# A change to a kernel

A Trainium2 kernel in raw Bass. Each change is traced through the code before it is run; then its result is given, and at the end why.

## The inputs

From the reference program:

~~~python
kernel_name = 'mk_xattn_seq_d2_seqx_r4_15ef7e'
~~~

The reference program's inputs, by name, type and shape:

~~~text
x: float32 [2, 512, 512]
ctx_2048: float32 [2, 1024, 512]
mask_Bx1xSxS2_ff0: float32 [2, 1, 512, 1024]
L0_xattn_Wq: float32 [512, 512]
L0_xattn_bq: float32 [512]
L0_xattn_Wk: float32 [512, 128]
L0_xattn_bk: float32 [128]
L0_xattn_Wv: float32 [512, 128]
L0_xattn_bv: float32 [128]
L0_xattn_Wo: float32 [512, 512]
L0_xattn_bo: float32 [512]
L0_xattn_gamma: float32 [512]
L0_xattn_beta: float32 [512]
L1_xattn_ln1_scale: float32 [512]
L1_xattn_ln1_offset: float32 [512]
L1_xattn_wq1: float32 [512, 2048]
L1_xattn_bq1: float32 [2048]
L1_xattn_wk1: float32 [512, 2048]
L1_xattn_bk1: float32 [2048]
L1_xattn_wv1: float32 [512, 2048]
L1_xattn_bv1: float32 [2048]
L1_xattn_wo1: float32 [2048, 512]
L1_xattn_bo1: float32 [512]
L1_xattn_bias_k1: float32 [1, 1, 16, 128]
L1_xattn_bias_v1: float32 [1, 1, 16, 128]
L1_xattn_ln2_scale: float32 [512]
L1_xattn_ln2_offset: float32 [512]
L1_xattn_wq2: float32 [512, 2048]
L1_xattn_bq2: float32 [2048]
L1_xattn_wk2: float32 [512, 2048]
L1_xattn_bk2: float32 [2048]
L1_xattn_wv2: float32 [512, 2048]
L1_xattn_bv2: float32 [2048]
L1_xattn_wo2: float32 [2048, 512]
L1_xattn_bo2: float32 [512]
L1_xattn_bias_k2: float32 [1, 1, 16, 128]
L1_xattn_bias_v2: float32 [1, 1, 16, 128]
L1_xattn_ln_mlp_scale: float32 [512]
L1_xattn_ln_mlp_offset: float32 [512]
L1_xattn_w_fc1: float32 [512, 2048]
L1_xattn_b_fc1: float32 [2048]
L1_xattn_w_fc2: float32 [2048, 512]
L1_xattn_b_fc2: float32 [512]
~~~

## The kernel

This version passes the check below. Parts that the changes do not touch are left out, as marked.

~~~python
from contextlib import ExitStack
import numpy as np
import concourse.bass as bass
from concourse import mybir
F32 = mybir.dt.float32
F32R = mybir.dt.float32r
BF16 = mybir.dt.bfloat16
F16 = mybir.dt.float16
ALU = mybir.AluOpType
ACT = mybir.ActivationFunctionType
AX = mybir.AxisListType
P = 128
B, L, S, D = 2, 512, 1024, 512
CT, LT, ST = D // P, L // P, S // P
KVH, GROUPS, HD = 8, 4, 16
NH0 = KVH * GROUPS
LAYERS, HEADS, KD = 2, 16, 128
PAIRS = HEADS // 2
F = 2048
FPAIRS = F // 256
SCALE0 = HD ** -0.5
SCALE1 = KD ** -0.5
EPS0, EPS1 = 1e-6, 1e-5
LOG_P_TOP = float(np.log(4096.0))
Q_ORDER = (0, 0, 1, 1, 0, 2)
K_ORDER = (0, 1, 0, 1, 2, 0)
STACK = HD * len(Q_ORDER)
# ... lines 28 to 47 stand in the diff
TURNS = 2 + LAYERS
TURN_ORDER = (2, 3, 0, 1)
PASSES = ((0, 0), (0, 1), (1, 0))
def build(nc, d):
    with ExitStack() as ctx:
        sems = {}
        def sem(name):
            sems[name] = ctx.enter_context(nc.semaphore(name))
            return sems[name]
        start = (nc.sbuf_base + 31) // 32 * 32
        at = [start]
        def sb(name, shape, dt, n=1):
# ... lines 60 to 66 left out
        hT = sb("hT", [P, CT, L], F32R, 2)
        x_res = sb("x_res", [P, LT, D], F32)
# ... lines 69 to 71 left out
        stg_o = sb("stg_o", [P, 2, D], F32)
# ... lines 73 to 82 left out
        region = at[0]
        q_stack = sb("q_stack", [STACK, NH0, L], BF16)
# ... lines 85 to 96 stand in the diff
        p16 = [sb(f"p16_{i}", [P, ST, P], F16, 2) for i in range(2)]
        end0 = at[0]
# ... lines 99 to 116 stand in the diff
        proj = sb("proj", [P, 512], F32, 2)
        projected_at = at[0]
# ... lines 119 to 122 left out
        turned_at = at[0]
        pT = [sb(f"pT{i}_", [P, ST, 256], F32R, 2) for i in range(2)]
        cT = sb("cT", [P, 2, L], F32R, 2)
# ... lines 126 to 135 left out
        r = sb("r", [P, STEPS], F32)
        ends.append(at[0])
# ... lines 138 to 143 stand in the diff
        assert at[0] <= turned_at
        assert max(ends) <= nc.sbuf_usable_end, (max(ends), nc.sbuf_usable_end)
        ps_s = [ctx.enter_context(nc.psum_tensor(f"ps_s{i}", [P, S], F32)) for i in range(2)]
        ps_t = [ctx.enter_context(nc.psum_tensor(f"ps_t{i}", [P, 512], F32)) for i in range(2)]
        ps_m = [ctx.enter_context(nc.psum_tensor(f"ps_m{i}", [P, 512], F32)) for i in range(2)]
# ... lines 149 to 152 left out
        mask_in, row_in, rows0_in = sem("mask_in"), sem("row_in"), sem("rows0_in")
        qk_in, v_in, o_in, bv_in = sem("qk_in"), sem("v_in"), sem("o_in"), sem("bv_in")
# ... lines 155 to 157 left out
        in_hi, in_lo, kv_lo = sem("in_hi"), sem("in_lo"), sem("kv_lo")
        qk_hi, qk_lo = sem("qk_hi"), sem("qk_lo")
        v_hi, v_lo = sem("v_hi"), sem("v_lo")
        o_hi, o_lo = sem("o_hi"), sem("o_lo")
        bank_filled = sem("bank_filled")
        bank_free = sem("bank_free")
        part_done = sem("part_done")
        v3_done = sem("v3_done")
        s0_filled, raw0_done, max0_done, exp0_done = sem("s0_filled"), sem("raw0_done"), sem("max0_done"), sem("exp0_done")
# ... lines 167 to 173 stand in the diff
        col_done = sem("col_done")
        proj_hi, proj_lo = sem("proj_hi"), sem("proj_lo")
        s_filled, raw_done, nm_done, exp_done = sem("s_filled"), sem("raw_done"), sem("nm_done"), sem("exp_done")
# ... lines 177 to 180 left out
        out_ready, batch_done = sem("out_ready"), sem("batch_done")
# ... lines 182 to 186 left out
        def k_half(h, i):
            return [x[:, i * 512:(i + 1) * 512] for x in kT[h]]
        def q_all(h):
            return [x[:] for x in qT[h]]
        def v_tiles(i):
            return [x[:, 2 * i:2 * i + 2, :] for x in v]
# ... lines 193 to 195 left out
        def _(sp):
# ... lines 197 to 199 left out
            def apart():
                sp.sem_inc(apart_sp, 1)
# ... lines 202 to 204 left out
            def load_qk(use, src):
                sp.wait_ge(qk_lo, 2 * use + 2)
                sp.dma_start(stg_qk[:], src).then_inc(qk_in, 16)
            def load_v(use, src):
                sp.wait_ge(v_lo, use + 1)
                sp.dma_start(stg_v[:], src).then_inc(v_in, 16)
            def load_o(use, src):
                sp.wait_ge(o_lo, use + 1)
                sp.dma_start(stg_o[:], src).then_inc(o_in, 16)
# ... lines 214 to 225 stand in the diff
                sp.dma_start(stg_o[:], d["rows0"].partition_broadcast(P)).then_inc(rows0_in, 16)
                load_qk(b * QK_B + 1, d["w0o"])
                for i in range(6):
                    sp.wait_ge(part_done, b * 6 + i + 1)
                    scr = scr_k[i, :, :, :] if i < 2 else scr_q[i - 2, :, :, :]
# ... lines 231 to 239 stand in the diff
                        dst = (k_stack[rows_j, :, i * 512:(i + 1) * 512] if i < 2 else
# ... lines 241 to 267 stand in the diff
                    sp.wait_ge(out_ready, b * LT + lt + 1)
# ... lines 269 to 274 stand in the diff
            pool.wait_ge(const_made, 1)
# ... lines 276 to 284 left out
            def lo_qk(use, slot):
                pool.wait_ge(qk_hi, 2 * use + slot + 1)
                flat = [w[:, slot].rearrange("p c n -> p (c n)") for w in wa]
                lo(flat[1], stg_qk[:, slot, :], flat[0]).then_inc(qk_lo, 1)
            def lo_v(use):
                pool.wait_ge(v_hi, use + 1)
                flat = [w[:, 2].rearrange("p c n -> p (c n)") for w in wa]
                lo(flat[1], stg_v[:], flat[0]).then_inc(v_lo, 1)
# ... lines 293 to 308 left out
            with pool.Fori(0, B) as b:
                pool.wait_ge(in_hi, b * (CT + 2) + 1)
                lo(w0kv[1][:], st_kv[:], w0kv[0][:]).then_inc(kv_lo, 1)
                lo_w0(b * QK_B, w0q)
# ... lines 313 to 321 stand in the diff
                        if len(dst[1].shape) == 3:
                            x = x.rearrange("p (s n) -> p s n", s=2)
                        lo(dst[1], x, dst[0]).then_inc(proj_lo, 1)
                    def lo_c(j):
# ... lines 326 to 351 stand in the diff
                        lo_proj(F_Q0, q_all(0))
                        lo_o(b * O_B + f)
# ... lines 354 to 363 left out
                        lo_proj(F_V[1], v_tiles(1))
                        lo_qk(b * QK_B + 4 + f, 0)
# ... lines 366 to 376 stand in the diff
                lo_o(b * O_B + V_B)
                for j in range(FPAIRS // 2):
                    more = j < FPAIRS // 2 - 1
# ... lines 380 to 386 left out
        def _(act):
# ... lines 388 to 392 left out
            def split_qk(use, slot):
                act.wait_ge(qk_in, 16 * (use + 1))
                copy(wa[0][:, slot].rearrange("p c n -> p (c n)"), stg_qk[:, slot, :]).then_inc(qk_hi, 1)
            def split_v(use):
                act.wait_ge(v_in, 16 * (use + 1))
                copy(wa[0][:, 2].rearrange("p c n -> p (c n)"), stg_v[:]).then_inc(v_hi, 1)
# ... lines 399 to 401 left out
            def root(k):
                act.wait_ge(var_done, k + 1)
                nc.scalar.activation(lnv[:, 1, :], lnv[:, 0, :], ACT.Sqrt).then_inc(sqrt_done, 1)
# ... lines 405 to 408 left out
            with act.Fori(0, B) as b:
# ... lines 410 to 413 left out
                    copy(ctxT[0][:, c, :], st_ctx[:, c, :]).then_inc(in_hi, 1)
# ... lines 415 to 420 stand in the diff
                    nc.scalar.activation(p0[t % 2][:], sm[t % 2][:], ACT.Exp,
                                         bias=nm0[1][:, t % 2:t % 2 + 1]).then_inc(exp0_done, 1)
# ... lines 423 to 439 left out
                    step0(t, t + 2 < STEPS0)
# ... lines 441 to 451 stand in the diff
                        if len(dst[0].shape) == 3:
# ... lines 453 to 467 left out
                    def c_halves(n, j):
                        act.wait_ge(bank_filled, n0 + n + 1)
                        copy(pextb[j % 2][:], ps_m[n % 2][:, 256:512]).then_inc(px_copied, 1)
# ... lines 471 to 493 stand in the diff
                    split_qk(b * QK_B + 3 + f0, 0)
                    turned(1)
# ... lines 496 to 505 stand in the diff
                            if t % 2 == 0:
                                c_halves(PV[t // 2 - 1], t // 2 - 1)
# ... lines 508 to 517 left out
                            if t == 7:
                                hi_proj(K1[0], F_K1[0], k_half(1, 0))
                                hi_proj(K1[1], F_K1[1], k_half(1, 1))
                            if t >= STEPS:
# ... lines 522 to 539 stand in the diff
                def gelu(fp):
                    act.wait_ge(g_lo, (b * FPAIRS + fp) * 2 + 2)
# ... lines 542 to 562 left out
        def _(pe):
            def passes(out, lhs, rhs, n_tiles, start=True, stop=True):
                for c in range(n_tiles):
                    for i, (x, y) in enumerate(PASSES):
                        mm = nc.tensor.matmul(out, lhs(x, c), rhs(y, c), start=start and c == 0 and i == 0,
                                              stop=stop and c == n_tiles - 1 and i == 2)
                return mm
            def free(n):
                pe.wait_ge(bank_free, n + 1)
# ... lines 572 to 580 left out
            def apart():
                pe.sem_inc(apart_pe, 1)
            pe.wait_ge(const_made, 2)
            pe.sem_inc(pv0_done, 2)
            with pe.Fori(0, B) as b:
# ... lines 586 to 661 left out
                n0 = nb + U_PROJ0
                pe.wait_ge(a0_done, KVH * LT * (b + 1))
                turn(b * TURNS, a0)
# ... lines 665 to 674 stand in the diff
                               lambda q, c: src[q][:, c, tokens], CT).then_inc(bank_filled, 1)
                    def project_k(n, h, i):
                        project(n, 1, h, ctxT, slice(i * 512, (i + 1) * 512))
                    def project_q(n, h):
                        project(n, 0, h, hT, slice(0, L))
                    def project_v(n, i):
                        free(n0 + n)
                        for s in range(2):
                            st = 2 * i + s
                            mm = passes(ps_m[n % 2][:, s * 256:(s + 1) * 256],
# ... lines 685 to 687 left out
                    def projected(k):
                        pe.wait_ge(proj_lo, F0 + k + 3)
# ... lines 690 to 705 left out
                    def turned(t):
                        pe.wait_ge(exp_done, T + t + 1)
                        for q in range(2):
                            pe.wait_ge(t_lo, 2 * (T + t) + q + 1)
                            for s in range(4):
                                st = 4 * q + s
                                mm = nc.tensor.transpose(ps_t[q][:, s * P:(s + 1) * P],
                                                         p[t % 2][:, st * P:(st + 1) * P], ident[:])
                            mm.then_inc(t_filled, 1)
                    def values(n, j):
# ... lines 716 to 720 left out
                                                pext[:, t:t + 1].to_broadcast([P, P]), ident[:])
# ... lines 722 to 766 stand in the diff
                        pe.wait_ge(qk_lo, 2 * (b * QK_B + 3 + f) + 4)
# ... lines 768 to 772 left out
                        scores(6)
# ... lines 774 to 788 stand in the diff
                        project_k(K1[0], 1, 0)
# ... lines 790 to 794 left out
                        pe.wait_ge(v_lo, b * V_B + f + 3)
# ... lines 796 to 827 stand in the diff
                def hidden(fp):
                    slot = fp % 2
                    pe.wait_ge(qk_lo, 2 * (b * QK_B + 2 + V_B + fp // 2) + slot + 3)
# ... lines 831 to 850 left out
        def _(dve):
            step = [0, 0]
            def link(ins):
                step[1] += 1
                ins.then_inc(dve_step, 1)
                dve.wait_ge(dve_step, step[0] + step[1])
            def apart():
                dve.sem_inc(apart_dve, 1)
            def section(start, count=None):
                if count is not None:
                    assert step[1] == count, (step[1], count)
                step[0], step[1] = start, 0
# ... lines 863 to 886 left out
            def normal(out, lt):
                return nc.vector.tensor_scalar(out[:, lt, :], x_res[:, lt, :], mean_var[:, lt, 0:1],
                                               lnv[:, 4, lt:lt + 1], sub, ALU.mult)
# ... lines 890 to 905 left out
            with dve.Fori(0, B) as b:
# ... lines 907 to 1006 left out
                n0 = nb + U_PROJ0
                for i, c in enumerate(TURN_ORDER):
                    dve.wait_ge(h_hi, CT * (b * TURNS) + i + 1)
# ... lines 1010 to 1031 stand in the diff
                        dve.wait_ge(bank_filled, n0 + n + 1)
                        dve.wait_ge(proj_lo, F0 + k + 1)
                        nc.vector.tensor_scalar(proj[k % 2][:], ps_m[n % 2][:], column(kind, h), None, ALU.add)\
                            .then_inc(bank_free, 1)
                    def add_bv(n, k):
# ... lines 1037 to 1047 left out
                    def extra_logits(n, h):
                        dve.wait_ge(bank_filled, n0 + n + 1)
                        src = ps_m[n % 2][:, 0:2 * LT].rearrange("p (l x) -> p l x", x=2)
                        nc.vector.tensor_reduce(lb[:, h, :], src, AX.X, ALU.add)
                        nc.vector.tensor_reduce(nlb[:, h, :], src, AX.X, ALU.add, negate=True).then_inc(bank_free, 1)
# ... lines 1053 to 1077 left out
                    def denominators(h):
                        hs = slice(h * LT, (h + 1) * LT)
                        dve.wait_ge(exp_done, T + (h + 1) * LT)
# ... lines 1081 to 1136 stand in the diff
                                at_cols = at_next
                            if t == 2:
# ... lines 1139 to 1141 left out
                            if t == 3:
# ... lines 1143 to 1152 stand in the diff
                                add_column(K1[0], F_K1[0], 1, 1)
# ... lines 1154 to 1181 stand in the diff
                norm(b * TURNS + 3, EPS1, lambda: None)
# ... lines 1183 to 1197 left out
DVE_NORM = 2 + 5
DVE_PROJ0 = 6 * 4 + 4 * 4
DVE_OUT0 = DVE_NORM + 3
DVE_B = DVE_PROJ0 + DVE_OUT0 + (LAYERS + 1) * DVE_NORM
# ... lines 1202 to 1214 left out
        "w0o": tiles(i["L0_xattn_Wo"]).reshape(P, 2, CT * 256),
# ... lines 1216 to 1246 left out
~~~

## The check

Each version is built for the chip and then run in the instruction-level simulator with its race detector on. The run must end, and the outputs must be finite and agree with the reference within bounds. A version can fail by a data race, a semaphore race, a deadlock, NaN or inf, wrong values, a read of memory that it has not written, or a refusal by the build. The simulator fills memory that was never written with NaN and refuses most reads of bytes that still belong to an earlier tile. The race detector takes semaphore waits and drains, with what follows from them, as order. Queue order serves between TensorE's matmuls and transposes, except in the row-tile case below; on another engine it does not order a compute instruction's write after an earlier compute instruction's read, whatever the distance. It also counts as data races, when nothing orders them, two engines on one PSUM bank and 32-partition quadrant, reads included; two matmuls from different row tiles of one tiling mode into one bank and quadrant; and two Pool instructions in which different Q7 cores both read or both write the same 16 partitions, the cores being counted from each operand's start partition. A wait on an engine's compute instruction covers its earlier compute instructions. Most reads of SBUF or PSUM bytes last written under another tensor's name are refused, padding included.

## Change 1, to the kernel above

~~~diff
--- before.py
+++ after.py
@@ -28,20 +28,21 @@
 VW = 64
 STEPS0 = LT * GROUPS
 STEPS = 2 * LT
-PRO_K0, PRO_K1, PRO_V, PRO_Q0, PRO_EX0, PRO_Q1, PRO_EX1 = 0, 2, (4, 5, 7, 10), 6, 8, 9, 11
-PV = (0, 3, 10, 15)
-Q0, K0, EX0, OUT0, Q1, K1, EX1, V, OUT1 = 1, (2, 4), 5, 6, 11, (12, 13), 14, (16, 17, 18, 19), 20
-LAST_PV, LAST_OUT0, LAST_OUT1 = (0, 1, 6, 7), 2, 8
-U_PRO, U_PAIR, U_LAST = 12, 24, 12
-U_PROJ0, U_OUT0 = 10, LT
-U_L0 = U_PROJ0 + U_OUT0
-U_LAYER = U_PRO + (PAIRS - 1) * U_PAIR + U_LAST
-U_MLP = 2 * FPAIRS
-U_B = U_L0 + LAYERS * U_LAYER + U_MLP
-FP_K0, FP_K1, FP_V, FP_Q0, FP_Q1 = (0, 1), (2, 3), (4, 5, 7, 9), 6, 8
+T_OUT, T_K0, T_K1, T_V, T_START = 0, (4, 5), (6, 7), (8, 9, 10), 11
+S_Q0, S_EX0, S_Q1, S_V3, S_EX1, U_START = range(6)
+PV = (0, 3, 9, 15)
+Q0, K0, EX0, OUT0, Q1 = 1, (2, 4), 5, (6, 7, 8, 10), 11
+K1, EX1, V, OUT1 = (12, 13), 14, (16, 17, 20, 22), (18, 19, 21, 23)
+L_PV, L_K0, L_OUT0, L_K1 = (0, 3, 7, 10), (1, 2), (4, 5, 6, 8), (9, 11)
+L_OUT1, L_V, L_START = (12, 13, 14, 15), (16, 17, 18), 19
+E_PV, E_OUT0, E_OUT1 = (0, 1, 5, 7), (2, 3, 4, 6), (8, 9, 10, 11)
+U_PROJ0, U_TAIL, U_PAIR, U_LAST, U_MLP = 10, T_START + U_START, 24, L_START + U_START, 2 * FPAIRS
+U_LOOP = [U_PROJ0 + U_TAIL + y * ((PAIRS - 1) * U_PAIR + U_LAST) for y in range(LAYERS)]
+U_END = [u + (PAIRS - 1) * U_PAIR for u in U_LOOP]
+U_B = U_END[-1] + 12 + U_MLP
 F_Q0, F_K0, F_Q1, F_K1, F_V = 0, (1, 2), 3, (4, 5), (6, 7, 8, 9)
+FS_K0, FS_K1, FS_V, FS_Q0, FS_Q1 = (0, 1), (2, 3), (4, 5, 6, 9), 7, 8
 F_PAIR = 10
-F_LAYER = PAIRS * F_PAIR
 QK_B = 2 + LAYERS * PAIRS + FPAIRS // 2
 V_B = LAYERS * PAIRS
 O_B = LAYERS * PAIRS + FPAIRS
@@ -85,12 +86,6 @@
         k_stack = sb("k_stack", [STACK, KVH, S], BF16)
         v3 = sb("v3", [P, ST, KVH, VW], BF16)
         mask = sb("mask", [P, LT, S], F32)
-        w0o = sb("w0o", [P, CT, D], F32R, 2)
-        parts_at = at[0]
-        a0 = sb("a0", [P, LT, D], F32)
-        nm0 = sb("nm0", [P, 2], F32, 2)
-        red0 = sb("red0", [P, GROUPS, HD], F32)
-        rden0 = sb("rden0", [P, GROUPS], F32)
         loop0 = at[0]
         sm = sb("sm", [P, S], F32, 2)
         p0 = sb("p0", [P, S], F32, 2)
@@ -99,18 +94,23 @@
         at[0] = loop0
         w0q = sb("w0q", [P, CT, D], F32R, 2)
         w0kv = sb("w0kv", [P, CT, 256], F32R, 2)
-        end0 = max(end0, at[0])
-        at[0] = end0
+        assert at[0] <= end0
+        at[0] = inputs_at = end0
+        w0o = sb("w0o", [P, CT, D], F32R, 2)
+        parts_at = at[0]
+        a0 = sb("a0", [P, LT, D], F32)
+        nm0 = sb("nm0", [P, 2], F32, 2)
+        red0 = sb("red0", [P, GROUPS, HD], F32)
+        rden0 = sb("rden0", [P, GROUPS], F32)
+        tmp0 = sb("tmp0", [P, 512], F32, 2)
+        ends = [at[0]]
         at[0] = parts_at
         parts = sb("parts", [P, 3, 512], BF16, 2)
-        at[0] = region
+        at[0] = inputs_at
         st_ctx = sb("st_ctx", [P, CT, S], F32)
         st_x = sb("st_x", [P, CT, L], F32)
         st_kv = sb("st_kv", [P, CT, 256], F32)
-        assert at[0] - region <= NH0 * L * 2
-        at[0] = end0
-        tmp0 = sb("tmp0", [P, 512], F32, 2)
-        ends = [at[0]]
+        ends.append(at[0])
         at[0] = region
         wa = sb("wa", [P, 3, CT, 256], F32R, 2)
         wo = sb("wo", [P, 2, D], F32R, 2)
@@ -138,6 +138,7 @@
         at[0] = turned_at
         h_tok = sb("h_tok", [P, LT, D], F32)
         h_fea = sb("h_fea", [P, CT, L], F32)
+        print("layout", region, projected_at - region, turned_at - region, at[0] - region, inputs_at - region, ends[0]-region, ends[1]-region,ends[2]-region, nc.sbuf_usable_end-region)
         at[0] = projected_at
         g = sb("g", [P, L], F32, 2)
         gT = [[sb(f"gT{k}{i}_", [P, L], F32R, 2) for i in range(2)] for k in range(2)]
@@ -167,7 +168,6 @@
         t0_filled, t0_hi, t0_lo = sem("t0_filled"), sem("t0_hi"), sem("t0_lo")
         pv0_done, pv0_free = sem("pv0_done"), sem("pv0_free")
         a0_done = sem("a0_done")
-        l0_done = sem("l0_done")
         row_added = sem("row_added")
         var_done, sqrt_done, ln_done = sem("var_done"), sem("sqrt_done"), sem("ln_done")
         turn_filled, h_done, h_hi, h_lo = sem("turn_filled"), sem("h_done"), sem("h_hi"), sem("h_lo")
@@ -214,12 +214,13 @@
             def load_bv(k, f):
                 sp.wait_ge(proj_lo, 2 + F_PAIR * k)
                 sp.dma_start(bv_row[:], d["bv"][f, :].partition_broadcast(P)).then_inc(bv_in, 16)
-            with sp.Fori(0, B) as b:
-                sp.wait_ge(batch_done, b + 1)
+            def inputs(b):
                 sp.dma_start(st_kv[:], d["w0kv"]).then_inc(kv_in, 16)
                 sp.dma_start(st_ctx[:], d["ctxT"][b, :, :, :]).then_inc(ctx_in, 16)
                 sp.dma_start(st_x[:], d["xT"][b, :, :, :]).then_inc(x_in, 16)
                 load_qk(b * QK_B, d["w0q"])
+            def batch(b, last):
+                sp.wait_ge(batch_done, b + 1)
                 sp.dma_start(mask[:], d["mask"][b, :, :, :]).then_inc(mask_in, 16)
                 sp.dma_start(x_res[:], d["x"][b, :, :, :]).then_inc(xres_in, 16)
                 load_row(b * TURNS, 0)
@@ -231,9 +232,6 @@
                     sp.dma_start(scr, parts[i % 2][:]).then_inc(scr_out, 16)
                     sp.wait_ge(scr_out, 16 * (b * 6 + i + 1))
                     apart()
-                    if i == 2:
-                        sp.wait_ge(in_lo, (b + 1) * (CT + 1))
-                        sp.wait_ge(kv_lo, b + 1)
                     for j in range(len(Q_ORDER)):
                         part = (K_ORDER if i < 2 else Q_ORDER)[j]
                         rows_j = slice(HD * j, HD * j + HD)
@@ -241,27 +239,28 @@
                                q_stack[rows_j, (i - 2) * 8:(i - 1) * 8, :])
                         src = scr[:, part, :].rearrange("(a e) n -> e a n", e=HD)
                         sp.dma_start(dst, src).then_inc(stack_in, 16)
+                def pair_loads(f, o=True):
+                    load_v(b * V_B + f, d["wv"][f, :, :])
+                    load_bv(b * V_B + f, f)
+                    load_qk(b * QK_B + 3 + f, d["wqk"][f + 1, :, :, :])
                 load_qk(b * QK_B + 2, d["wqk"][0, :, :, :])
-                sp.wait_ge(l0_done, b + 1)
-                apart()
-                with sp.Fori(0, LAYERS) as y:
+                for y in range(LAYERS):
+                    pair_loads(y * PAIRS)
                     load_row(b * TURNS + 1 + y, y + 1)
-                    f0 = y * PAIRS
-                    load_v(b * V_B + f0, d["wv"][f0, :, :])
-                    load_bv(b * V_B + f0, f0)
-                    load_qk(b * QK_B + 3 + f0, d["wqk"][f0 + 1, :, :, :])
                     with sp.Fori(0, PAIRS - 1) as pr:
-                        f = f0 + pr
+                        f = y * PAIRS + pr
                         load_o(b * O_B + f, d["wo"][f, :, :, :])
-                        load_v(b * V_B + f + 1, d["wv"][f + 1, :, :])
-                        load_bv(b * V_B + f + 1, f + 1)
-                        load_qk(b * QK_B + 4 + f, d["wqk"][f + 2, :, :, :])
-                    load_o(b * O_B + f0 + PAIRS - 1, d["wo"][f0 + PAIRS - 1, :, :, :])
+                        pair_loads(f + 1)
+                    f = y * PAIRS + PAIRS - 1
+                    load_o(b * O_B + f, d["wo"][f, :, :, :])
                 load_row(b * TURNS + 3, 3)
                 load_o(b * O_B + V_B, d["wo"][V_B, :, :, :])
                 for j in range(FPAIRS // 2):
                     if j < FPAIRS // 2 - 1:
                         load_qk(b * QK_B + 3 + V_B + j, d["wqk"][V_B + 1 + j, :, :, :])
+                    elif not last:
+                        sp.wait_ge(h_lo, CT * (b * TURNS + 4))
+                        inputs(b + 1)
                     for fp in range(2 * j + 1, min(2 * j + 3, FPAIRS)):
                         load_o(b * O_B + V_B + fp, d["wo"][V_B + fp, :, :, :])
                 for lt in range(LT):
@@ -269,6 +268,10 @@
                     sp.dma_start(d["out"][b, :, lt, :], x_res[:, lt, :]).then_inc(out_done, 16)
                 sp.wait_ge(out_done, 16 * LT * (b + 1))
                 apart()
+            inputs(0)
+            with sp.Fori(0, B - 1) as b:
+                batch(b, False)
+            batch(B - 1, True)
         @block.gpsimd
         def _(pool):
             nc.gpsimd.memset(ident[:], 0.0).then_inc(const_made, 1)
@@ -313,9 +316,7 @@
                 pool.wait_ge(xres_in, 16 * (b + 1))
                 add_row(b * TURNS)
                 lo_w0(b * QK_B + 1, w0o)
-                lo_qk(b * QK_B + 2, 0)
-                lo_qk(b * QK_B + 2, 1)
-                with pool.Fori(0, LAYERS) as y:
+                for y in range(LAYERS):
                     def lo_proj(k, dst):
                         pool.wait_ge(proj_hi, F0 + k + 1)
                         x = proj[k % 2][:]
@@ -326,26 +327,30 @@
                         pool.wait_ge(c_hi, 4 * it + j + 1)
                         h, off = j // 2, (j % 2) * 256
                         lo(cT[1][:, h, off:off + 256], cf[j % 2][:], cT[0][:, h, off:off + 256]).then_inc(c_lo, 1)
-                    it = (b * LAYERS + y) * PAIRS
                     f0 = y * PAIRS
+                    it = b * V_B + f0
                     F0 = it * F_PAIR
-                    lo_v(b * V_B + f0)
-                    for h in range(2):
+                    if y == 0:
+                        lo_qk(b * QK_B + 2, 0)
+                        lo_qk(b * QK_B + 2, 1)
+                        lo_v(it)
                         for i in range(2):
-                            lo_proj((FP_K0, FP_K1)[h][i], k_half(h, i))
+                            lo_proj(FS_K0[i], k_half(0, i))
+                        for i in range(2):
+                            lo_proj(FS_K1[i], k_half(1, i))
+                    for i in range(2):
+                        lo_proj(FS_V[i], v_tiles(i))
                     lo_turn(b * TURNS + 1 + y)
+                    lo_proj(FS_V[2], v_tiles(2))
+                    lo_proj(FS_Q0, q_all(0))
+                    lo_proj(FS_Q1, q_all(1))
+                    lo_proj(FS_V[3], v_tiles(3))
                     pool.wait_ge(ln_done, (b * 3 + y + 1) * LT)
-                    lo_proj(FP_V[0], v_tiles(0))
-                    lo_proj(FP_V[1], v_tiles(1))
-                    lo_proj(FP_Q0, q_all(0))
-                    lo_proj(FP_V[2], v_tiles(2))
-                    lo_proj(FP_Q1, q_all(1))
-                    lo_proj(FP_V[3], v_tiles(3))
                     add_row(b * TURNS + 1 + y)
                     lo_qk(b * QK_B + 3 + f0, 0)
                     lo_qk(b * QK_B + 3 + f0, 1)
                     with pool.Fori(0, PAIRS - 1) as pr:
-                        it = (b * LAYERS + y) * PAIRS + pr
+                        it = b * V_B + f0 + pr
                         f = f0 + pr
                         F0 = (it + 1) * F_PAIR
                         lo_c(0)
@@ -366,11 +371,23 @@
                         lo_proj(F_V[2], v_tiles(2))
                         lo_proj(F_V[3], v_tiles(3))
                         lo_qk(b * QK_B + 4 + f, 1)
-                    it = (b * LAYERS + y) * PAIRS + PAIRS - 1
+                    it = b * V_B + f0 + PAIRS - 1
+                    F0 = (it + 1) * F_PAIR
+                    more = y + 1 < LAYERS
                     lo_c(0)
+                    if more:
+                        lo_proj(FS_K0[0], k_half(0, 0))
                     lo_o(b * O_B + f0 + PAIRS - 1)
-                    for j in range(1, 4):
-                        lo_c(j)
+                    if more:
+                        lo_proj(FS_K0[1], k_half(0, 1))
+                        lo_v(b * V_B + f0 + PAIRS)
+                    lo_c(1)
+                    lo_c(2)
+                    if more:
+                        lo_proj(FS_K1[0], k_half(1, 0))
+                    lo_c(3)
+                    if more:
+                        lo_proj(FS_K1[1], k_half(1, 1))
                 lo_turn(b * TURNS + 3)
                 pool.wait_ge(ln_done, (b * 3 + 3) * LT)
                 add_row(b * TURNS + 3)
@@ -415,6 +432,8 @@
                 act.wait_ge(x_in, 16 * (b + 1))
                 copy(hT[0][:], st_x[:]).then_inc(in_hi, 1)
                 split_w0(b * QK_B, w0q)
+                act.wait_ge(in_lo, (b + 1) * (CT + 1))
+                act.wait_ge(kv_lo, b + 1)
                 split_w0(b * QK_B + 1, w0o)
                 def exp0(t):
                     act.wait_ge(max0_done, t0 + t + 1)
@@ -441,11 +460,7 @@
                 for i, c in enumerate(TURN_ORDER):
                     act.wait_ge(turn_filled, CT * (b * TURNS) + i + 1)
                     copy(hT[0][:, c, :], turned_bank(c)).then_inc(h_hi, 1)
-                root(b * TURNS)
-                act.wait_ge(l0_done, b + 1)
-                split_qk(b * QK_B + 2, 0)
-                split_qk(b * QK_B + 2, 1)
-                with act.Fori(0, LAYERS) as y:
+                for y in range(LAYERS):
                     def hi_proj(n, k, dst):
                         act.wait_ge(bank_free, n0 + n + 3)
                         x = proj[k % 2][:]
@@ -471,23 +486,29 @@
                         act.wait_ge(bank_free, n0 + n + 3)
                         h, off = j // 2, (j % 2) * 256
                         copy(cT[0][:, h, off:off + 256], cf[j % 2][:]).then_inc(c_hi, 1)
-                    it = (b * LAYERS + y) * PAIRS
                     f0 = y * PAIRS
+                    it = b * V_B + f0
                     T = it * STEPS
-                    n0 = b * U_B + U_L0 + y * U_LAYER
-                    split_v(b * V_B + f0)
+                    n0 = b * U_B + (U_PROJ0 if y == 0 else U_END[y - 1])
+                    start, vs = (T_START, T_V) if y == 0 else (L_START, L_V)
+                    if y == 0:
+                        split_qk(b * QK_B + 2, 0)
+                        split_qk(b * QK_B + 2, 1)
+                        split_v(it)
+                        root(b * TURNS)
+                        for i in range(2):
+                            hi_proj(T_K0[i], FS_K0[i], k_half(0, i))
+                        for i in range(2):
+                            hi_proj(T_K1[i], FS_K1[i], k_half(1, i))
                     root(b * TURNS + 1 + y)
-                    for h in range(2):
-                        for i in range(2):
-                            hi_proj((PRO_K0, PRO_K1)[h] + i, (FP_K0, FP_K1)[h][i], k_half(h, i))
+                    for i in range(2):
+                        hi_proj(vs[i], FS_V[i], v_tiles(i))
                     turn_hi(b * 3 + y)
-                    hi_proj(PRO_V[0], FP_V[0], v_tiles(0))
-                    hi_proj(PRO_V[1], FP_V[1], v_tiles(1))
-                    hi_proj(PRO_Q0, FP_Q0, q_all(0))
-                    hi_proj(PRO_V[2], FP_V[2], v_tiles(2))
+                    hi_proj(vs[2], FS_V[2], v_tiles(2))
+                    hi_proj(start + S_Q0, FS_Q0, q_all(0))
                     exp(0)
-                    hi_proj(PRO_Q1, FP_Q1, q_all(1))
-                    hi_proj(PRO_V[3], FP_V[3], v_tiles(3))
+                    hi_proj(start + S_Q1, FS_Q1, q_all(1))
+                    hi_proj(start + S_V3, FS_V[3], v_tiles(3))
                     exp(1)
                     turned(0)
                     exp(2)
@@ -496,10 +517,10 @@
                     exp(3)
                     split_qk(b * QK_B + 3 + f0, 1)
                     with act.Fori(0, PAIRS - 1) as pr:
-                        it = (b * LAYERS + y) * PAIRS + pr
+                        it = b * V_B + f0 + pr
                         f = f0 + pr
                         T = it * STEPS
-                        n0 = b * U_B + U_L0 + y * U_LAYER + U_PRO + pr * U_PAIR
+                        n0 = b * U_B + U_LOOP[y] + pr * U_PAIR
                         for t in range(2, STEPS + 2):
                             turned(t)
                             exp(t + 2)
@@ -522,18 +543,28 @@
                                 for i in range(2 * (t - STEPS), 2 * (t - STEPS) + 2):
                                     hi_proj(V[i], F_V[i], v_tiles(i))
                                 split_qk(b * QK_B + 4 + f, t - STEPS)
-                    it = (b * LAYERS + y) * PAIRS + PAIRS - 1
+                    it = b * V_B + f0 + PAIRS - 1
                     T = it * STEPS
-                    n0 = b * U_B + U_L0 + (y + 1) * U_LAYER - U_LAST
+                    n0 = b * U_B + U_END[y]
+                    more = y + 1 < LAYERS
+                    pvs = L_PV if more else E_PV
                     for t in range(2, STEPS):
                         turned(t)
                         if t + 2 < STEPS:
                             exp(t + 2)
                         if t % 2 == 0:
-                            c_halves(LAST_PV[t // 2 - 1], t // 2 - 1)
+                            c_halves(pvs[t // 2 - 1], t // 2 - 1)
+                        if t in (2, 3) and more:
+                            hi_proj(L_K0[t - 2], FS_K0[t - 2], k_half(0, t - 2))
                         if t == 2:
                             split_o(b * O_B + f0 + PAIRS - 1)
-                    c_halves(LAST_PV[3], 3)
+                        if t == 3 and more:
+                            split_v(b * V_B + f0 + PAIRS)
+                    if more:
+                        hi_proj(L_K1[0], FS_K1[0], k_half(1, 0))
+                    c_halves(pvs[3], 3)
+                    if more:
+                        hi_proj(L_K1[1], FS_K1[1], k_half(1, 1))
                 root(b * TURNS + 3)
                 turn_hi(b * 3 + 2)
                 split_o(b * O_B + V_B)
@@ -665,10 +696,10 @@
                 pe.wait_ge(h_lo, CT * (b * TURNS + 1))
                 pe.wait_ge(qk_lo, 2 * (b * QK_B) + 6)
                 for lt in range(LT):
-                    free(n0 + lt)
-                    passes(ps_m[lt % 2][:], lambda x, c: hT[x][:, c, lt * P:(lt + 1) * P],
+                    free(n0 + T_OUT + lt)
+                    passes(ps_m[(T_OUT + lt) % 2][:], lambda x, c: hT[x][:, c, lt * P:(lt + 1) * P],
                            lambda y, c: w0o[y][:, c, :], CT).then_inc(bank_filled, 1)
-                with pe.Fori(0, LAYERS) as y:
+                for y in range(LAYERS):
                     def project(n, slot, h, src, tokens):
                         free(n0 + n)
                         passes(ps_m[n % 2][:], lambda x, c: wa[x][:, slot, c, h * P:(h + 1) * P],
@@ -722,45 +753,48 @@
                         pe.wait_ge(t_lo, 2 * (T + 2 * j + 2) + 2)
                         passes(ps_m[n % 2][:, 0:256], lambda x, st: v[x][:, st, h * P:(h + 1) * P],
                                lambda q, st: pT[j % 2][q][:, st, :], ST).then_inc(bank_filled, 1)
-                    def output(n, h):
+                    def output(ns, h, lts):
                         pe.wait_ge(c_lo, 4 * it + 2 * h + 2)
-                        for lt in range(LT):
-                            free(n0 + n + lt)
-                            passes(ps_m[(n + lt) % 2][:], lambda x, c: cT[x][:, h, lt * P:(lt + 1) * P],
+                        for n, lt in zip(ns, lts):
+                            free(n0 + n)
+                            passes(ps_m[n % 2][:], lambda x, c: cT[x][:, h, lt * P:(lt + 1) * P],
                                    lambda q, c: wo[q][:, h, :], 1).then_inc(bank_filled, 1)
-                    it = (b * LAYERS + y) * PAIRS
                     f0 = y * PAIRS
+                    it = b * V_B + f0
                     F0, T = it * F_PAIR, it * STEPS
-                    n0 = nb + U_L0 + y * U_LAYER
-                    pe.wait_ge(qk_lo, 2 * (b * QK_B + 2 + f0) + 4)
-                    for h in range(2):
+                    if y == 0:
+                        start, vs = T_START, T_V
+                        pe.wait_ge(qk_lo, 2 * (b * QK_B + 2) + 4)
                         for i in range(2):
-                            project_k((PRO_K0, PRO_K1)[h] + i, h, i)
+                            project_k(T_K0[i], 0, i)
+                        for i in range(2):
+                            project_k(T_K1[i], 1, i)
+                    else:
+                        n0, start, vs = nb + U_END[y - 1], L_START, L_V
+                    pe.wait_ge(v_lo, it + 2)
+                    for i in range(3):
+                        project_v(vs[i], i)
                     turn(b * TURNS + 1 + y, h_tok, (b * 3 + y) * LT)
-                    pe.wait_ge(v_lo, b * V_B + f0 + 2)
-                    project_v(PRO_V[0], 0)
-                    project_v(PRO_V[1], 1)
                     pe.wait_ge(h_lo, CT * (b * TURNS + 2 + y))
-                    project_q(PRO_Q0, 0)
-                    project_v(PRO_V[2], 2)
+                    project_q(start + S_Q0, 0)
                     pe.wait_ge(col_done, 2 * (it + 1))
-                    extra_logits(PRO_EX0, FP_Q0, 0)
+                    extra_logits(start + S_EX0, FS_Q0, 0)
                     scores(0)
-                    project_q(PRO_Q1, 1)
-                    project_v(PRO_V[3], 3)
-                    extra_logits(PRO_EX1, FP_Q1, 1)
+                    project_q(start + S_Q1, 1)
+                    project_v(start + S_V3, 3)
+                    extra_logits(start + S_EX1, FS_Q1, 1)
                     scores(1)
                     turned(0)
                     scores(2)
                     turned(1)
                     scores(3)
                     with pe.Fori(0, PAIRS - 1) as pr:
-                        it = (b * LAYERS + y) * PAIRS + pr
+                        it = b * V_B + f0 + pr
                         f = f0 + pr
                         F0, T = (it + 1) * F_PAIR, it * STEPS
-                        n0 = nb + U_L0 + y * U_LAYER + U_PRO + pr * U_PAIR
+                        n0 = nb + U_LOOP[y] + pr * U_PAIR
                         turned(2)
-                        projected(FP_Q1 - F_PAIR)
+                        projected(FS_Q1 - F_PAIR)
                         scores(4)
                         projected(-1)
                         values(PV[0], 0)
@@ -774,15 +808,18 @@
                         values(PV[1], 1)
                         project_k(K0[1], 0, 1)
                         turned(5)
-                        scores(7)
                         pe.wait_ge(col_done, 2 * (it + 2))
                         extra_logits(EX0, F_Q0, 0)
+                        scores(7)
                         pe.wait_ge(o_lo, b * O_B + f + 2)
-                        output(OUT0, 0)
+                        output(OUT0[0:1], 0, [0])
                         turned(6)
+                        output(OUT0[1:2], 0, [1])
                         projected(F_K0[1])
                         scores(8)
+                        output(OUT0[2:3], 0, [2])
                         values(PV[2], 2)
+                        output(OUT0[3:4], 0, [3])
                         project_q(Q1, 1)
                         turned(7)
                         scores(9)
@@ -796,32 +833,48 @@
                         project_v(V[0], 0)
                         project_v(V[1], 1)
                         turned(9)
+                        output(OUT1[0:1], 1, [0])
                         scores(11)
+                        output(OUT1[1:2], 1, [1])
                         project_v(V[2], 2)
+                        output(OUT1[2:3], 1, [2])
                         project_v(V[3], 3)
-                        output(OUT1, 1)
-                    it = (b * LAYERS + y) * PAIRS + PAIRS - 1
+                        output(OUT1[3:4], 1, [3])
+                    it = b * V_B + f0 + PAIRS - 1
                     F0, T = (it + 1) * F_PAIR, it * STEPS
-                    n0 = nb + U_L0 + (y + 1) * U_LAYER - U_LAST
+                    n0 = nb + U_END[y]
+                    more = y + 1 < LAYERS
+                    pvs, out0, out1 = (L_PV, L_OUT0, L_OUT1) if more else (E_PV, E_OUT0, E_OUT1)
                     turned(2)
-                    projected(FP_Q1 - F_PAIR)
+                    projected(FS_Q1 - F_PAIR)
                     scores(4)
                     projected(-1)
-                    values(LAST_PV[0], 0)
+                    values(pvs[0], 0)
+                    if more:
+                        pe.wait_ge(qk_lo, 2 * (b * QK_B + 2 + f0 + PAIRS) + 4)
+                        project_k(L_K0[0], 0, 0)
                     turned(3)
                     scores(5)
+                    if more:
+                        project_k(L_K0[1], 0, 1)
                     turned(4)
                     scores(6)
-                    values(LAST_PV[1], 1)
+                    values(pvs[1], 1)
                     turned(5)
                     scores(7)
+                    pe.wait_ge(o_lo, b * O_B + f0 + PAIRS + 1)
+                    output(out0[0:2], 0, [0, 1])
                     turned(6)
-                    pe.wait_ge(o_lo, b * O_B + f0 + PAIRS + 1)
-                    output(LAST_OUT0, 0)
-                    values(LAST_PV[2], 2)
+                    output(out0[2:3], 0, [2])
+                    values(pvs[2], 2)
+                    output(out0[3:4], 0, [3])
                     turned(7)
-                    values(LAST_PV[3], 3)
-                    output(LAST_OUT1, 1)
+                    if more:
+                        project_k(L_K1[0], 1, 0)
+                    values(pvs[3], 3)
+                    if more:
+                        project_k(L_K1[1], 1, 1)
+                    output(out1, 1, range(LT))
                 n0 = nb + U_B - U_MLP
                 turn(b * TURNS + 3, h_tok, (b * 3 + 2) * LT)
                 pe.wait_ge(h_lo, CT * (b * TURNS + 4))
@@ -1010,22 +1063,10 @@
                     nc.vector.tensor_tensor(hT[1][:, c, :], turned_bank(c), f32(hT[0][:, c, :]), sub).then_inc(h_lo, 1)
                 dve.wait_ge(row_added, b * TURNS + 2)
                 for lt in range(LT):
-                    dve.wait_ge(bank_filled, n0 + lt + 1)
-                    nc.vector.tensor_tensor(x_res[:, lt, :], ps_m[lt % 2][:], x_res[:, lt, :], ALU.add)\
+                    dve.wait_ge(bank_filled, n0 + T_OUT + lt + 1)
+                    nc.vector.tensor_tensor(x_res[:, lt, :], ps_m[(T_OUT + lt) % 2][:], x_res[:, lt, :], ALU.add)\
                         .then_inc(bank_free, 1)
-                dve.wait_ge(bank_free, n0 + LT + 2)
-                apart()
-                norm(b * TURNS, EPS0, lambda: None)
-                for lt in range(LT):
-                    mm = normal(x_res, lt)
-                link(mm)
-                dve.wait_ge(rows0_in, 16 * (b + 1))
-                for i, op in enumerate((ALU.mult, ALU.add)):
-                    for lt in range(LT):
-                        mm = nc.vector.tensor_tensor(x_res[:, lt, :], x_res[:, lt, :], stg_o[:, i, :], op)
-                    link(mm)
-                dve.sem_inc(l0_done, 1)
-                with dve.Fori(0, LAYERS) as y:
+                for y in range(LAYERS):
                     def column(kind, h):
                         return cols[:, bass.ds(at_cols + kind * HEADS + h, 1)]
                     def add_column(n, k, kind, h):
@@ -1081,56 +1122,84 @@
                         nc.vector.tensor_tensor(z[:, hs], sums[:, hs], pext[:, hs], ALU.add).then_inc(den_done, 1)
                         dve.wait_ge(den_done, 4 * it + 2 * h + 1)
                         nc.vector.reciprocal(r[:, hs], z[:, hs]).then_inc(den_done, 1)
-                    def output(n, h):
+                    def output(ns, h, lts):
                         dve.wait_ge(den_done, 4 * it + 2 * h + 2)
-                        for lt in range(LT):
-                            dve.wait_ge(bank_filled, n0 + n + lt + 1)
+                        for n, lt in zip(ns, lts):
+                            dve.wait_ge(bank_filled, n0 + n + 1)
                             t = h * LT + lt
                             nc.vector.scalar_tensor_tensor(
-                                out=x_res[:, lt, :], in0=ps_m[(n + lt) % 2][:], scalar=r[:, t:t + 1],
+                                out=x_res[:, lt, :], in0=ps_m[n % 2][:], scalar=r[:, t:t + 1],
                                 in1=x_res[:, lt, :], op0=ALU.mult, op1=ALU.add).then_inc(bank_free, 1)
-                    it = (b * LAYERS + y) * PAIRS
+                    f0 = y * PAIRS
+                    it = b * V_B + f0
                     F0, T = it * F_PAIR, it * STEPS
-                    n0 = nb + U_L0 + y * U_LAYER
                     at_cols = y * 4 * HEADS
-                    section(b * DVE_B + DVE_PROJ0 + DVE_OUT0 + y * DVE_NORM, DVE_OUT0)
-                    def between():
+                    if y == 0:
+                        start, vs = T_START, T_V
+                        def k0():
+                            for i in range(2):
+                                add_column(T_K0[i], FS_K0[i], 1, 0)
+                        dve.wait_ge(bank_free, n0 + LT + 2)
+                        apart()
+                        norm(b * TURNS, EPS0, k0)
+                        for lt in range(LT):
+                            mm = normal(x_res, lt)
+                        link(mm)
+                        dve.wait_ge(rows0_in, 16 * (b + 1))
+                        for i, op in enumerate((ALU.mult, ALU.add)):
+                            for lt in range(LT):
+                                mm = nc.vector.tensor_tensor(x_res[:, lt, :], x_res[:, lt, :], stg_o[:, i, :], op)
+                            link(mm)
                         for i in range(2):
-                            add_column(PRO_K0 + i, FP_K0[i], 1, 0)
-                    dve.wait_ge(bank_free, n0 + 2)
-                    apart()
-                    norm(b * TURNS + 1 + y, EPS1, between)
+                            add_column(T_K1[i], FS_K1[i], 1, 1)
+                    else:
+                        n0, start, vs = nb + U_END[y - 1], L_START, L_V
+                        dve.wait_ge(bank_free, n0 + L_OUT1[LT - 1] + 3)
+                        apart()
+                    section(b * DVE_B + DVE_PROJ0 + DVE_OUT0 + y * DVE_NORM, DVE_OUT0 if y == 0 else DVE_NORM)
+                    def v01():
+                        dve.wait_ge(bv_in, 16 * (it + 1))
+                        for i in range(2):
+                            add_bv(vs[i], FS_V[i])
+                    norm(b * TURNS + 1 + y, EPS1, v01)
                     tokens_normal()
-                    for i in range(2):
-                        add_column(PRO_K1 + i, FP_K1[i], 1, 1)
                     extra_columns(it)
                     features(b * TURNS + 1 + y, y * 2 * CT)
-                    dve.wait_ge(bv_in, 16 * (b * V_B + y * PAIRS + 1))
-                    add_bv(PRO_V[0], FP_V[0])
-                    add_bv(PRO_V[1], FP_V[1])
-                    add_column(PRO_Q0, FP_Q0, 0, 0)
-                    add_bv(PRO_V[2], FP_V[2])
-                    extra_logits(PRO_EX0, 0)
-                    maxima(0, PRO_EX0)
-                    add_column(PRO_Q1, FP_Q1, 0, 1)
-                    add_bv(PRO_V[3], FP_V[3])
-                    extra_logits(PRO_EX1, 1)
-                    maxima(1, PRO_EX1)
+                    add_bv(vs[2], FS_V[2])
+                    add_column(start + S_Q0, FS_Q0, 0, 0)
+                    extra_logits(start + S_EX0, 0)
+                    maxima(0, start + S_EX0)
+                    add_column(start + S_Q1, FS_Q1, 0, 1)
+                    add_bv(start + S_V3, FS_V[3])
+                    extra_logits(start + S_EX1, 1)
+                    maxima(1, start + S_EX1)
                     turned(0)
                     maxima(2)
                     turned(1)
                     maxima(3)
-                    dve.wait_ge(row_added, b * TURNS + 2 + y + 1)
+                    dve.wait_ge(row_added, b * TURNS + 3 + y)
                     apart()
                     with dve.Fori(0, PAIRS - 1) as pr:
-                        it = (b * LAYERS + y) * PAIRS + pr
+                        it = b * V_B + f0 + pr
                         F0, T = (it + 1) * F_PAIR, it * STEPS
-                        n0 = nb + U_L0 + y * U_LAYER + U_PRO + pr * U_PAIR
+                        n0 = nb + U_LOOP[y] + pr * U_PAIR
                         at_this = y * 4 * HEADS + pr * 2
                         at_next = at_this + 2
                         for t in range(2, STEPS + 2):
                             turned(t)
+                            if t == 5:
+                                extra_logits(EX0, 0)
+                            if t == 6:
+                                output(OUT0[1:2], 0, [1])
+                            if t == 9:
+                                output(OUT1[0:1], 1, [0])
                             maxima(t + 2, {6: EX0, 8: EX1}.get(t))
+                            if t == 5:
+                                output(OUT0[0:1], 0, [0])
+                            if t == 6:
+                                output(OUT0[2:3], 0, [2])
+                            if t == 9:
+                                output(OUT1[1:2], 1, [1])
                             if t % 2 == 0:
                                 at_cols = at_this
                                 extra_value(PV[t // 2 - 1], t // 2 - 1)
@@ -1143,10 +1212,8 @@
                                 add_column(K0[0], F_K0[0], 1, 0)
                             if t == 4:
                                 add_column(K0[1], F_K0[1], 1, 0)
-                            if t == 5:
-                                extra_logits(EX0, 0)
-                                output(OUT0, 0)
                             if t == 6:
+                                output(OUT0[3:4], 0, [3])
                                 add_column(Q1, F_Q1, 0, 1)
                                 denominators(1)
                             if t == 7:
@@ -1154,28 +1221,45 @@
                                 add_column(K1[1], F_K1[1], 1, 1)
                                 extra_logits(EX1, 1)
                             if t == 8:
-                                dve.wait_ge(bv_in, 16 * (b * V_B + y * PAIRS + pr + 2))
-                            if t >= STEPS:
-                                for i in range(2 * (t - STEPS), 2 * (t - STEPS) + 2):
-                                    add_bv(V[i], F_V[i])
-                        output(OUT1, 1)
-                    it = (b * LAYERS + y) * PAIRS + PAIRS - 1
-                    T = it * STEPS
-                    n0 = nb + U_L0 + (y + 1) * U_LAYER - U_LAST
-                    at_cols = y * 4 * HEADS + (PAIRS - 1) * 2
+                                dve.wait_ge(bv_in, 16 * (it + 2))
+                                add_bv(V[0], F_V[0])
+                                add_bv(V[1], F_V[1])
+                        add_bv(V[2], F_V[2])
+                        output(OUT1[2:3], 1, [2])
+                        add_bv(V[3], F_V[3])
+                        output(OUT1[3:4], 1, [3])
+                    it = b * V_B + f0 + PAIRS - 1
+                    F0, T = (it + 1) * F_PAIR, it * STEPS
+                    n0 = nb + U_END[y]
+                    more = y + 1 < LAYERS
+                    pvs, out0, out1 = (L_PV, L_OUT0, L_OUT1) if more else (E_PV, E_OUT0, E_OUT1)
+                    at_this, at_next = y * 4 * HEADS + (PAIRS - 1) * 2, (y + 1) * 4 * HEADS
                     for t in range(2, STEPS):
                         turned(t)
                         if t + 2 < STEPS:
                             maxima(t + 2)
-                        if t == 2:
+                        if t == 5:
                             denominators(0)
+                            output(out0[0:2], 0, [0, 1])
                         if t == 6:
                             denominators(1)
-                            output(LAST_OUT0, 0)
+                            output(out0[2:3], 0, [2])
                         if t % 2 == 0:
-                            extra_value(LAST_PV[t // 2 - 1], t // 2 - 1)
-                    extra_value(LAST_PV[3], 3)
-                    output(LAST_OUT1, 1)
+                            at_cols = at_this
+                            extra_value(pvs[t // 2 - 1], t // 2 - 1)
+                        at_cols = at_next
+                        if t in (2, 3) and more:
+                            add_column(L_K0[t - 2], FS_K0[t - 2], 1, 0)
+                        if t == 6:
+                            output(out0[3:4], 0, [3])
+                        if t == 7 and more:
+                            add_column(L_K1[0], FS_K1[0], 1, 1)
+                    at_cols = at_this
+                    extra_value(pvs[3], 3)
+                    if more:
+                        at_cols = at_next
+                        add_column(L_K1[1], FS_K1[1], 1, 1)
+                    output(out1, 1, range(LT))
                 section(b * DVE_B + DVE_PROJ0 + DVE_OUT0 + LAYERS * DVE_NORM, DVE_NORM)
                 dve.wait_ge(bank_free, nb + U_B - U_MLP + 2)
                 apart()
~~~

### Trace

1. Hunks, in order.
- Constants: unit numbers renumbered (T_, S_, L_, E_ groups, U_LOOP, U_END, FS_ groups); these choose `ps_m[n % 2]` and thresholds of `bank_filled`, `bank_free`, `proj_lo`.
- Layout: `w0o`, `a0`, `nm0`, `red0`, `rden0`, `tmp0` move to `inputs_at`; `st_ctx`, `st_x`, `st_kv` overlay them; a `print` is added.
- Semaphores: `l0_done` removed.
- SP: `inputs(b)` split off and prefetched in the MLP; the `i == 2` waits and the `l0_done` wait removed; layers unrolled in Python; `pair_loads`; last batch peeled.
- Pool: layers unrolled; first projections reordered, with `more` blocks in the last pair.
- ACT: waits on `in_lo` and `kv_lo` before `split_w0(..., w0o)`; `l0_done` wait removed; same reordering.
- PE: `output` takes lists of units; outputs are interleaved with scores and values.
- DVE: same reordering; layer-0 norm moves inside `y == 0`; `l0_done` increment removed.

2. Layout in bytes from `region`. `q_stack` 32768, `k_stack` 16384, `v3` 8192 and `mask` 16384 give `loop0` = 73728. `sm` 8192, `p0` 8192 and `p16` 8192 give `end0` = 98304. `w0q` 16384 + `w0kv` 8192 also ends at 98304, so `assert at[0] <= end0` holds with equality. `w0o` covers 98304 to 114688, `parts_at` is 114688, `a0` ends at 122880. `st_ctx` covers exactly `w0o`, `st_x` exactly `a0`, and `st_kv` covers 122880 to 126976, that is `nm0`, `red0`, `rden0` and most of `tmp0`. The limit is in an omitted line and the total is lower than a full SBUF partition by far; no space doubt arises from these lines.

3. Does `w0o` overwrite `st_ctx` before it is read? ACT writes `w0o[0]` after `act.wait_ge(in_lo, (b + 1) * (CT + 1))` = 5 for b=0, so every hi and lo read of `st_ctx` and `st_x` is over. `kv_lo` covers `st_kv`. That closes `w0o`. `parts` lies over `st_x`: a K part needs only `ctxT`, and the PE and DVE waits that would put the `st_x` reads first are in omitted lines 586 to 661 and 907 to 1006. This stays open and carries no verdict.

4. Prefetch: `sp.wait_ge(h_lo, CT * (b * TURNS + 4))`, 16 for b=0, comes before `inputs(1)`. It means that the last turn's `h_fea` and `h_tok` reads are over. The MLP buffers `g` and `gT` start at `projected_at` = 36864 and end at 36864 + 4096 + 8192 = 49152, below 98304. The stage bytes are therefore clear of the printed MLP buffers. ACT's next-batch write `copy(hT[0][:], st_x[:])` comes after ACT's own last gelu, whose input is the last hidden product; w0q at 73728 and up is clear of 49152. Line 542 onward is omitted, but nothing printed contradicts this.

5. Does the prefetch starve `stg_qk`? QK uses per batch: 0, 1, 2, then 3+f for f = 0..15 (to 18), then 19, 20, 21: 22 = `QK_B`. `inputs(1)` is use 22 and waits `qk_lo` 46, met by the lo of use 21, loaded at j=2 before the stalls of j=3. Of this batch's loads, only `load_o` of fp=7 comes behind it. No cycle shows in the printed lines.

6. Now the removed `l0_done`. It had three parts: DVE `dve.sem_inc(l0_done, 1)` after the `stg_o` multiply and add, the SP wait ahead of all layer loads, and the ACT wait ahead of `split_qk`. What did the SP wait protect? `stg_o` is used twice: `sp.dma_start(stg_o[:], d["rows0"].partition_broadcast(P)).then_inc(rows0_in, 16)`, read by DVE in `nc.vector.tensor_tensor(x_res[:, lt, :], x_res[:, lt, :], stg_o[:, i, :], op)`; and the output weights, `sp.dma_start(stg_o[:], src)` in `load_o`. Which line now keeps the first `load_o` behind the DVE reads?

7. SP for b=0, in order after the six parts: `load_qk(2)` waits `qk_lo` 6; `load_v(0)` waits `v_lo` 1; `load_bv` waits `proj_lo` 2; `load_qk(3)` waits `qk_lo` 8; `load_row(1, 1)`; then pr=0 `load_o(0)`, with `sp.wait_ge(o_lo, use + 1)` = 1.
- `o_lo`: PE waits `b * O_B + f + 2`, so use 0 brings it to 2 and its starting value is 1. `O_B` = 24 counts 16 pairs and 8 MLP blocks; the `rows0` load has no number and its read no increment. The wait at 1 says nothing about DVE.
- `v_lo` 1 and `proj_lo` 2 are starting values too: the first lo gives `v_lo` 2 (PE waits `it + 2`), and the first projection gives `proj_lo` 3.

8. Could `qk_lo` 8 order it? It comes from `lo_qk(2, 0)` and `lo_qk(2, 1)` on Pool, which wait on ACT's `split_qk(2, ...)`. ACT issues those directly after the `h_hi` copies and before `root(b * TURNS)`. The DVE reads of `stg_o` come after `norm(b * TURNS, EPS0, k0)`, which needs that later root. So the chain behind `qk_lo` 8 ends before the DVE reads; it contains only earlier work. Pool has also no wait on the layer-0 norm: after `add_row(b * TURNS)` and `lo_w0` it goes straight to `lo_qk(2, 0)`.

9. Could `load_row(1, 1)` order it? Its body is omitted (202 to 204). The buffer it fills is consumed by Pool's `add_row(0)`, which needs `xres_in` and not the norm. DVE waits `row_added` at b*TURNS+2 before the additions, so `add_row(0)` itself precedes them. The natural release thus precedes the `stg_o` reads; the unseen line could only order this by waiting on something unrelated to its buffer.

10. Result at b=0: the `load_o(0)` DMA writes `stg_o` with nothing placing it after DVE's multiply and add. SP also never waits on `rows0_in`. The Trainium skill states, in its DMA page, that two DMAs on the same engine or queue are not ordered and only the completion semaphore gives order. Every schedule has this gap. In b=1 the same holds: use 24 waits `o_lo` 25, reached by the previous batch's last use.

11. Remaining places. DVE `section` counts: for y=0 the norm's 7 links plus 1 for `normal` and 2 for the rows give 10 = `DVE_OUT0`; y=1 counts `DVE_NORM`. Unit numbers: OUT0 (6, 7, 8, 10), K1 (12, 13), V (16, 17, 20, 22), OUT1 (18, 19, 21, 23) with PV (0, 3, 9, 15), Q0 1, K0 (2, 4), EX0 5, Q1 11 and EX1 14 use all 24 once, in PE's issue order: EX0 5, 6, 7, 8, values 9, output 10, Q1 11. DVE drains 5, 6, 7, 8, 9, 10, 11 in the same order. The last-pair list 0 to 15 is drained in order as well. No deadlock appears here.

12. Weighing: the `parts` over `st_x` overlay is possible but rests on unseen lines. The `stg_o` reuse is unordered on every schedule; if the weights land early, DVE would also multiply by wrong rows, but the detector reports the conflict itself. The forecast is a data race on `stg_o` between the first output-weight load and the layer-0 row reads.

Verdict before the run: it fails with a data race (chance of passing: 8 in 100).

### Result

The version failed with a data race.

~~~text
RaceCondition: Single-core race (core 0)
READ(stg_o_57) without proper synchronization with prior op WRITE(stg_o_57) that updates o_in to 16, but this READ only waited on o_in >= 0. The prior op is SDMA packets on HWDGE queue of SP (qSPDynamicHW) engines 0,1,2,3,4,5,6,7,8,9,10,11,12,13,14,15 (#61 on engine 0).
Prior Instruction I-255 :  SP DMACopy out=[dt.float32@stg_o_57_set:[[1024, 128], [1, 1024]], R64[SP_bcreg0_lo:SP_bcreg0_hi]] in=[dt.float32@in_wo_set:R[SP_tmp_253][[1024, 128], [1, 1024]], R64[SP_bcreg0_lo:SP_bcreg0_hi]] queue=qSPDynamicHW mode=Copy oob_is_err=True cce_op=AluOpType.bypass single_packet=False ant_dge_precooked=True  update:S[o_in]+=16
Current Instruction I-9207 : DVE TensorTensor wait:S[rows0_in]>=R[DVE_tmp_8404] out=[dt.float32@x_res_53_set:[[2048, 128], [1, 512]]] in=[dt.float32@x_res_53_set:[[2048, 128], [1, 512]], dt.float32@stg_o_57_set:[[1024, 128], [1, 512]]] op=AluOpType.mult 
~~~

## Trying a fix

Steps 6 to 10 found this fault: the write that raises `o_in` to 16 is SP's first `load_o`; DVE's `TensorTensor` waits only on `rows0_in`. SP needs a count raised after both row operations, directly before that load.

~~~diff
--- before.py
+++ after.py
@@ -169,4 +169,5 @@
         pv0_done, pv0_free = sem("pv0_done"), sem("pv0_free")
         a0_done = sem("a0_done")
+        l0_done = sem("l0_done")
         row_added = sem("row_added")
         var_done, sqrt_done, ln_done = sem("var_done"), sem("sqrt_done"), sem("ln_done")
@@ -248,4 +249,7 @@
                     pair_loads(y * PAIRS)
                     load_row(b * TURNS + 1 + y, y + 1)
+                    if y == 0:
+                        sp.wait_ge(l0_done, b + 1)
+                        apart()
                     with sp.Fori(0, PAIRS - 1) as pr:
                         f = y * PAIRS + pr
@@ -1151,4 +1155,5 @@
                                 mm = nc.vector.tensor_tensor(x_res[:, lt, :], x_res[:, lt, :], stg_o[:, i, :], op)
                             link(mm)
+                        dve.sem_inc(l0_done, 1)
                         for i in range(2):
                             add_column(T_K1[i], FS_K1[i], 1, 1)
~~~

The last `link(mm)` waits for the row reads before `l0_done` rises, so `load_o(0)` starts after them in each batch. DVE needs only loads that SP has issued by then, so no cycle arises. The early loads and ACT's early splits stay. The remaining risk is a second fault hidden so far, chiefly the prefetch over layer buffers whose offsets are in left-out lines, or a wrong unit number in the reordered pairs. Chance of passing: 77 in 100.

The patched version passed the check.

The pass bears out the ordering in the simulator; the patched version was not run on a chip. The patch cures the fault: the added wait sits before the first `load_o`, the load that needs it. It gives up only a little, the removal of `l0_done` and an earlier start of that load and of the `load_v` behind it on SP. The wait could not stand before `pair_loads(0)`: ACT now runs `split_v(it)`, which waits for the load in `load_v`, before `root(b * TURNS)`. DVE's norm needs that root before it can raise `l0_done`, so SP, ACT and DVE would wait for each other.

## Why change 1 failed

The DMA write that refills a buffer read by a compute engine must be ordered after the last read of its old contents, by waits or drains and what follows from them; this comes from the check's rule that semaphore waits and drains give order, and from the two uses of `stg_o` in the code. Before change 1, `sp.wait_ge(l0_done, b + 1)` stood ahead of every `load_o` of the batch. A chip could multiply by weights instead of rows (not run).

The trace in hindsight. The forecast was right, by the right cause. Steps 6 to 8 and 10 decided it.

At least three statements are wrong or unsupported, none of them deciding. Step 4 puts the end at "36864 + 4096 + 8192 = 49152". `gT` is 2 x 2 tensors of two 2048-byte slots, 16384 bytes, so the end is 57344. It is still below 73728, and the conclusion stands. Step 6 puts the removed SP wait "ahead of all layer loads"; the diff shows `load_qk(b * QK_B + 2, d["wqk"][0, :, :, :])` before it, but every `load_o` came after it, so the question it asks about `stg_o` is right. Step 2 says that the limit is in an omitted line; `assert max(ends) <= nc.sbuf_usable_end` is printed and only its value is not, and its "by far" is unsupported, since `region` and the later ends depend on left-out lines.

Step 9 rests on left-out bodies of `load_row` and `add_row`. Step 3 left `parts` over `st_x` open; the patched version keeps that overlay and passes, so the check reports no race there. Step 11's clean unit order and step 5's absence of a cycle agree with that pass.

To carry over. When a change removes a semaphore, list every buffer that its waits protected. For a staging buffer with two users, check that the second load waits on something later than the first user's last read, not on a counter that only the second user advances.
